# A change to a kernel

A Trainium2 kernel in raw Bass. Each change is traced through the code before it is run; then its result is given, and at the end why.

## The inputs

The reference program's inputs, by name, type and shape:

~~~text
x: float32 [1, 1024, 128]
cond_1024: float32 [1, 128]
ctx_1024: float32 [1, 6404, 128]
L0_xcond_q_mu: float32 [1, 1, 128]
L0_xcond_q_logsig: float32 [1, 1, 128]
L0_xcond_lnkv_g: float32 [128]
L0_xcond_lnkv_b: float32 [128]
L0_xcond_lnq_g: float32 [128]
L0_xcond_lnq_b: float32 [128]
L0_xcond_lnm_g: float32 [128]
L0_xcond_lnm_b: float32 [128]
L0_xcond_lnp_g: float32 [128]
L0_xcond_lnp_b: float32 [128]
L0_xcond_wk: float32 [128, 128]
L0_xcond_bk: float32 [128]
L0_xcond_wv: float32 [128, 128]
L0_xcond_bv: float32 [128]
L0_xcond_wq: float32 [128, 128]
L0_xcond_bq: float32 [128]
L0_xcond_wu: float32 [128, 128]
L0_xcond_bu: float32 [128]
L0_xcond_w1: float32 [128, 128]
L0_xcond_b1: float32 [128]
L0_xcond_w2: float32 [128, 128]
L0_xcond_b2: float32 [128]
L0_ffn_ln1_w: float32 [128]
L0_ffn_ln1_b: float32 [128]
L0_ffn_q_w: float32 [128, 128]
L0_ffn_q_b: float32 [128]
L0_ffn_k_w: float32 [128, 128]
L0_ffn_k_b: float32 [128]
L0_ffn_v_w: float32 [128, 128]
L0_ffn_v_b: float32 [128]
L0_ffn_o_w: float32 [128, 128]
L0_ffn_o_b: float32 [128]
L0_ffn_ln2_w: float32 [128]
L0_ffn_ln2_b: float32 [128]
L0_ffn_router_w: float32 [128, 16]
L0_ffn_fc1_w: float32 [16, 128, 512]
L0_ffn_fc1_b: float32 [16, 512]
L0_ffn_fc2_w: float32 [16, 512, 128]
L0_ffn_fc2_b: float32 [16, 128]
L1_xcond_ln1_w: float32 [128]
L1_xcond_ln1_b: float32 [128]
L1_xcond_ln2_w: float32 [128]
L1_xcond_ln2_b: float32 [128]
L1_xcond_Wq: float32 [1024, 128]
L1_xcond_Wkv: float32 [2048, 128]
L1_xcond_Wo: float32 [128, 1024]
L1_ffn_rW1: float32 [128, 256]
L1_ffn_rb1: float32 [256]
L1_ffn_rW2: float32 [256, 4]
L1_ffn_rb2: float32 [4]
L1_ffn_We1: float32 [4, 128, 512]
L1_ffn_be1: float32 [4, 512]
L1_ffn_We2: float32 [4, 512, 128]
L1_ffn_be2: float32 [4, 128]
~~~

## The kernel

This version passes the check below. Parts that the changes do not touch are left out, as marked.

~~~python
import concourse.bass as bass
from concourse import mybir
from contextlib import ExitStack
F32 = mybir.dt.float32
F32R = mybir.dt.float32r
BF16 = mybir.dt.bfloat16
U32 = mybir.dt.uint32
ALU = mybir.AluOpType
ACT = mybir.ActivationFunctionType
AX = mybir.AxisListType.X
ds = bass.ds
P = 128
D = 128
TOKENS = 1024
TT = TOKENS // P
# ... lines 16 to 18 left out
EPS = 1e-5
NEG = -1e30
# ... lines 21 to 26 left out
GROUP = 4
# ... lines 28 to 39 left out
E1 = 4
F1 = 512
FB1 = F1 // P
R1 = 256
RB1 = R1 // P
# ... lines 45 to 48 left out
COL_N = [1] * 16 + [RB1, E1 * FB1, E0 * FB0]
# ... lines 50 to 55 left out
        self.sem, self.total = sem, 0
    def at(self, n):
        return self.total + n
# ... lines 59 to 65 left out
        self.ps = ctx.enter_context(nc.psum_tensor("banks", [P, 8, 512], F32))
    def sb(self, name, shape, dtype=F32, ctx=None):
        self.names += 1
        return (ctx or self.ctx).enter_context(self.nc.sbuf_tensor(f"{name}_{self.names}", shape, dtype))
    def sig(self, name, again=False):
        if name not in self.signals:
            self.signals[name] = self.ended.pop() if again and self.ended else \
                Signal(self.ctx.enter_context(self.nc.semaphore(name)))
        return self.signals[name]
# ... lines 75 to 78 left out
    def col(self, name, n=0):
        at = sum(COL_N[:COLS.index(name)]) + n
        return self.cols[:, at:at + 1]
# ... lines 82 to 87 left out
def layernorm_rows(k, src, dst, gain=None, shift=None, twice=False):
    step, rooted = k.sig("norm_step"), k.sig("norm_rooted")
# ... lines 90 to 113 left out
        def _(pool):
            pool.wait_ge(step.sem, variance)
            pool.tensor_tensor(k.stat[:, 2, 0:TT], k.moments[:, 0:TT, 1], k.half[:, 0:TT],
                               ALU.pow).then_inc(rooted.sem, 1)
    rooted.total += 1
def norms_and_clears(k, once, twice, turned, queries_by_row, keys_by_row, values, zeros, mask, peaks):
    S = {name: k.sig("norms_" + name) for name in ("scaled", "rooted", "cleared", "normed", "turned", "kept", "hidden")}
# ... lines 121 to 134 left out
            v.wait_ge(S["rooted"].sem, S["rooted"].at(1))
            for t in range(TT):
                v.tensor_scalar(twice[:, t, :], k.x[:, t, :], k.moments[:, t, 0:1], k.stat[:, 2, t:t + 1], ALU.subtract,
                                ALU.mult).then_inc(S["normed"].sem, 1)
            v.wait_ge(S["turned"].sem, S["turned"].at(4))
# ... lines 140 to 142 left out
            v.wait_ge(S["rooted"].sem, S["rooted"].at(2))
# ... lines 144 to 146 left out
            last.then_inc(S["hidden"].sem, 1)
            v.wait_ge(S["hidden"].sem, S["hidden"].at(1))
            v.tensor_tensor(once[:], once[:], k.row_of_tiles("L0_ffn_o_b", TT), ALU.add).then_inc(S["hidden"].sem, 1)
        @block.tensor
        def _(pe):
            for t in range(TT):
                pe.wait_ge(S["normed"].sem, S["normed"].at(t + 1))
                pe.transpose(k.ps[:, t // 4, t % 4 * P:(t % 4 + 1) * P], twice[:, t, :],
                             k.ident[:]).then_inc(S["turned"].sem, 1)
        @block.scalar
        def _(act):
            act.wait_ge(S["turned"].sem, S["turned"].at(TT))
            act.activation(turned[:, 512:1024], k.ps[:, 1, :], ACT.Identity, bias=k.col("L0_ffn_ln1_b"),
                           scale=k.col("L0_ffn_ln1_w")).then_inc(S["kept"].sem, 1)
        @block.gpsimd
        def _(pool):
            pool.wait_ge(S["scaled"].sem, S["scaled"].at(1))
            pool.tensor_tensor(k.stat[:, 2, 0:TT], root[:, 0, 0:TT], k.half[:, 0:TT], ALU.pow).then_inc(S["rooted"].sem, 1)
            pool.memset(values[:], 0.0).then_inc(S["cleared"].sem, 1)
            pool.wait_ge(S["scaled"].sem, S["scaled"].at(2))
            pool.tensor_tensor(k.shift[:, 0:TT], root[:, 1, 0:TT], k.half[:, 0:TT], ALU.pow).then_inc(S["rooted"].sem, 1)
            pool.memset(mask[:], 0.0).then_inc(S["cleared"].sem, 1)
            pool.memset(peaks[:], NEG).then_inc(S["cleared"].sem, 1)
            pool.wait_ge(S["cleared"].sem, S["cleared"].at(5))
# ... lines 171 to 173 left out
    turned, kept = k.sig("turned"), k.sig("turned_kept")
    with k.nc.Block() as block:
        @block.tensor
        def _(pe):
            for t in range(TT):
                pe.transpose(k.ps[:, t // 4, t % 4 * P:(t % 4 + 1) * P], src[:, t, :],
                             k.ident[:]).then_inc(turned.sem, 1)
        @block.vector
        def _(v):
            v.wait_ge(turned.sem, turned.at(4))
            if gain is None:
                v.tensor_copy(dst[:, 0:512], k.ps[:, 0, :]).then_inc(kept.sem, 1)
            else:
                v.tensor_scalar(dst[:, 0:512], k.ps[:, 0, :], gain, shift, ALU.mult, ALU.add).then_inc(kept.sem, 1)
        @block.scalar
        def _(act):
            act.wait_ge(turned.sem, turned.at(TT))
            if gain is None:
                act.activation(dst[:, 512:1024], k.ps[:, 1, :], ACT.Copy).then_inc(kept.sem, 1)
            else:
                act.activation(dst[:, 512:1024], k.ps[:, 1, :], ACT.Identity, bias=shift,
                               scale=gain).then_inc(kept.sem, 1)
    turned.total += TT
    kept.total += 2
def project_rows(k, src, w, take):
    ready = k.sig("rows_ready")
    with k.nc.Block() as block:
        @block.tensor
        def _(pe):
            for t in range(TT):
                pe.matmul(k.ps[:, t // 4, t % 4 * P:(t % 4 + 1) * P], src[:, t * P:(t + 1) * P], w, start=True,
                          stop=True).then_inc(ready.sem, 1)
        @block.vector
        def _(v):
            v.wait_ge(ready.sem, ready.at(TT))
            take(v, k.ps[:, 0:2, :].rearrange("p b (t d) -> p (b t) d", d=D))
    ready.total += TT
def keep(k, v, instruction):
    k.sig("vector_step").link(v, instruction)
PIECES = CT // PREP + 1
LAG = 3
RING = 3
def slot_attention(k, A):
    nc = k.nc
    W = PREP * P
    N = CT + 1
    S = {name: k.sig("slot_" + name) for name in (
        "constants", "columns", "rows", "squares", "x", "varied", "rooted", "shifted", "normed", "turned", "kept", "keys", "high",
        "low", "scaled", "biases", "bias_kept", "transposed", "arranged", "combined", "combined_kept", "sigma", "x_varied",
        "x_rooted", "x_normed", "spread", "made", "q_varied", "q_rooted", "q_normed", "q_turned", "q_kept", "q_made", "q_high",
        "q_low", "scored", "largest", "bias", "expd", "copied", "inverted", "subbed", "weighed", "weighed_high",
        "valued", "added", "cleared", "counted", "summed", "vsum", "biased", "rows_biased", "updated", "rows_made", "m_varied", "m_rooted",
        "m_normed", "m_turned", "m_kept", "w1_made", "gelu", "w2_made", "p_varied", "p_rooted")}
    loaded = [k.sig(f"context_loaded_{n}") for n in range(PIECES)]
    halves = (range(0, 4), range(4, 8))
    columns = (slice(0, 512), slice(512, 1024))
# ... lines 230 to 234 left out
    def wait(engine, name, n):
        if n > 0:
            engine.wait_ge(S[name].sem, n)
# ... lines 238 to 242 left out
        sb = lambda name, shape, dtype=F32: k.sb(name, shape, dtype, ctx=ctx)
        k_high = sb("k_high", [P, CTX], F32R)
        k_low = sb("k_low", [P, CTX], F32R)
        rows = sb("context_rows", [P, N, D])
        slots = sb("slots", [P, TT, D])
        normed = sb("slots_normed", [P, TT, D])
        turned = sb("slots_turned", [P, TOKENS])
        hidden = sb("slots_hidden", [P, TOKENS])
        update = sb("slots_update", [P, TOKENS])
        q_high = sb("q_high", [P, TOKENS], F32R)
        q_low = sb("q_low", [P, TOKENS], F32R)
        probs = sb("slot_probs", [P, RING, TOKENS])
# ... lines 255 to 264 left out
        bias = sb("slot_key_bias", [P, 1])
# ... lines 266 to 268 left out
        both = sb("slot_row_bias", [P, D])
        bn = sb("slot_bn", [P, TT, 6])
        moments = sb("slot_moments", [P, TT, 2])
# ... lines 272 to 297 left out
                sp.dma_start(k.rows[:], A["rows"].partition_broadcast(P)).then_inc(S["rows"].sem, 16)
# ... lines 299 to 509 left out
                    done("varied", v.tensor_scalar(k.moments[0:r, a:b, 1], k.moments[0:r, a:b, 1], EPS, None, ALU.add))
# ... lines 511 to 514 left out
                    done("shifted", v.scalar_tensor_tensor(out=k.shift[0:r, a:b], in0=k.moments[0:r, a:b, 0], scalar=-1.0,
                                                           in1=k.stat[0:r, 2, a:b], op0=ALU.mult, op1=ALU.mult))
# ... lines 517 to 551 left out
                    done("bias", v.tensor_scalar(small[0:n, r, 1:2], small[0:n, r, 0:1], -SLOT_SCALE, None, ALU.mult))
# ... lines 553 to 702 left out
                            done("counted", pool.tensor_tensor(sums[0:n], sums[0:n], rows[0:n, i, :], ALU.add))
# ... lines 704 to 723 left out
    S = {name: k.sig("parts_" + name) for name in ("laid", "projected", "whole", "high", "low", "zeroed")}
# ... lines 725 to 727 left out
        def _(pool):
            pool.memset(keys_by_row[:, :, :, ONE:ONE + 1].bitcast(F32), 1.0).then_inc(S["laid"].sem, 1)
            pool.memset(values[:, :, :, HD0:HD0 + 1], 1.0).then_inc(S["laid"].sem, 1)
            pool.affine_select(out=mask[:], in_=mask[:], compare_op=ALU.is_ge, fill=NEG, base=0, pattern=[[-1, P]],
                               channel_multiplier=1).then_inc(S["laid"].sem, 1)
            pool.memset(zeros[:], 0.0).then_inc(S["zeroed"].sem, 1)
            pool.wait_ge(S["laid"].sem, S["laid"].at(3))
        @block.sync
        def _(sp):
            sp.wait_ge(S["zeroed"].sem, S["zeroed"].at(1))
            sp.dma_start(sent[0:E0 * CAP, :].rearrange("(p r) d -> p (r d)", p=P), zeros[:]) \
              .then_inc(k.sig("experts_zeroed").sem, 16)
            sp.wait_ge(k.sig("experts_zeroed").sem, 16)
        first = SQUARE.index("L0_ffn_q_w")
        assert SQUARE[first:first + 3] == ["L0_ffn_q_w", "L0_ffn_k_w", "L0_ffn_v_w"]
        halves = (slice(0, 4), slice(4, 8))
# ... lines 744 to 746 left out
        def _(pe):
            for t in range(TT):
                pe.matmul(k.ps[:, t, 0:3 * D], xaT[:, t * P:(t + 1) * P],
                          k.squares[:, first:first + 3, :].rearrange("p n d -> p (n d)"), start=True,
                          stop=True).then_inc(S["projected"].sem, 1)
# ... lines 752 to 810 left out
def causal_attention(k, hidden, xaT, spare, context, sent):
    nc = k.nc
    with ExitStack() as ctx:
# ... lines 814 to 819 left out
        probs = k.sb("causal_probs", [P, 3, GROUP, TOKENS], ctx=ctx)
# ... lines 821 to 828 left out
        S = {name: k.sig("causal_" + name, True) for name in (
            "made", "taken_vector", "taken_scalar", "piece", "peaked", "negated", "selected", "added", "kept",
            "inverted")}
# ... lines 832 to 835 left out
        place = {unit: n for n, unit in enumerate(units)}
        by_vector = [unit for unit in units if unit[0] in ("fill", "back")]
        by_scalar = [unit for unit in units if unit[0] not in ("fill", "back")]
        taken = {unit: ("taken_vector", n + 1) for n, unit in enumerate(by_vector)}
# ... lines 840 to 847 left out
        def wait(engine, name, n):
            if n > 0:
                engine.wait_ge(S[name].sem, S[name].at(n))
# ... lines 851 to 856 left out
        with nc.Block() as block:
# ... lines 858 to 886 left out
                    last.then_inc(S["added"].sem, 1)
# ... lines 888 to 958 left out
                def keep(unit, tile):
                    wait_made(act, unit)
                    act.activation(tile[:].rearrange("p (b c) -> p b c", b=2), slot(unit),
                                   ACT.Copy).then_inc(S["taken_scalar"].sem, 1)
# ... lines 963 to 981 left out
            def _(pool):
                for g in range(NG):
                    for j in range(TT):
                        wait(pool, "taken_scalar", first_score[g, j])
                        diagonal = probs[:, j % 3, :, 0:P]
                        pool.affine_select(out=diagonal, in_=diagonal, compare_op=ALU.is_ge, fill=0.0, base=0,
                                           pattern=[[0, GROUP], [1, P]],
                                           channel_multiplier=-1).then_inc(S["selected"].sem, 1)
def route(k, xt, xtT, router, weights, scatter, gather):
    nc = k.nc
    with ExitStack() as ctx:
        sb = lambda name, shape, dtype=F32: k.sb(name, shape, dtype, ctx=ctx)
        logits = sb("logits", [P, TT, E0])
        best = sb("best", [P, TT, 8])
        place = sb("best_place", [P, TT, 8], U32)
        placef = sb("best_placef", [P, TT, 2])
        probs = sb("router_probs", [P, TT, E0])
        total = sb("router_total", [P, TT, 1])
        chosen = sb("chosen", [P, TT, 2 * E0])
        before = sb("chosen_before", [P, TT + 1, 2 * E0])
# ... lines 1002 to 1006 left out
        expert = sb("expert_number", [P, E0])
# ... lines 1008 to 1010 left out
        with nc.Block() as block:
            @block.gpsimd
            def _(pool):
                pool.iota(expert[:], [[1, E0]], base=0, channel_multiplier=0,
                          allow_small_or_imprecise_dtypes=True).then_inc(made.sem, 1)
                pool.iota(spare[:], [[2 * P, TT], [1, 2]], base=E0 * CAP, channel_multiplier=2,
                          allow_small_or_imprecise_dtypes=True).then_inc(made.sem, 1)
# ... lines 1018 to 1023 left out
            def _(pe):
                pe.wait_ge(k.sig("router_loaded").sem, 16)
                for t in range(TT):
                    pe.matmul(k.ps[:, 0, t * E0:(t + 1) * E0], xtT[:, t * P:(t + 1) * P], router[:], start=True,
                              stop=True).then_inc(ready.sem, 1)
            @block.vector
            def _(v):
                v.wait_ge(ready.sem, ready.at(TT))
                keep(k, v, v.tensor_copy(logits[:].rearrange("p t e -> p (t e)"), k.ps[:, 0, 0:TT * E0]))
                for t in range(TT):
                    keep(k, v, v.max(best[:, t, :], logits[:, t, :]))
                    keep(k, v, v.max_index(place[:, t, :], best[:, t, :], logits[:, t, :]))
                keep(k, v, v.tensor_copy(placef[:], place[:, :, 0:2]))
                keep(k, v, v.tensor_tensor(probs[:], logits[:], best[:, :, 0:1].to_broadcast([P, TT, E0]),
                                           ALU.subtract))
# ... lines 1039 to 1042 left out
            def _(act):
                act.activation(probs[:], probs[:], ACT.Exp).then_inc(exp_s.sem, 1)
# ... lines 1045 to 1060 left out
        with nc.Block() as block:
            @block.tensor
            def _(pe):
                pe.matmul(k.ps[:, 1, 0:TT * 2 * E0], upper[:], chosen[:].rearrange("p t e -> p (t e)"), start=True,
                          stop=False)
                pe.matmul(k.ps[:, 1, 0:TT * 2 * E0], k.ones[:], before[:, 0:TT, :].rearrange("p t e -> p (t e)"),
                          start=False, stop=True).then_inc(ready.sem, 1)
            @block.vector
            def _(v):
                both = lambda tile: tile[:].rearrange("p t (n e) -> p t n e", n=2)
# ... lines 1071 to 1098 left out
def sixteen_experts(k, A, xt, hidden_rows, weights, scatter, gather, sent, back):
    nc = k.nc
    got = nc.dram_tensor("experts_out", [E0 * CAP, D], F32, kind="Internal").ap()
    RING = 4
    S = {name: k.sig("expert_" + name) for name in (
        "sent", "biases", "bias_scaled", "turned", "input", "up", "gelu", "down", "scaled", "stored", "combined", "summed")}
    ROWS_IN = [k.sig(f"expert_rows_{n}") for n in range(E0 // RING)]
    BACK = [k.sig(f"expert_back_{t}") for t in range(TT)]
    LOADED = [k.sig(f"expert_loaded_{r}") for r in range(RING)]
    with ExitStack() as ctx:
        rows = k.sb("expert_rows", [P, E0, D], ctx=ctx)
        inputs = k.sb("expert_inputs_turned", [P, E0, P], ctx=ctx)
        w1 = k.sb("expert_w1", [P, RING, F0], ctx=ctx)
        w2 = k.sb("expert_w2", [P, RING, FB0, D], ctx=ctx)
        b2 = k.sb("expert_b2", [P, E0, D], ctx=ctx)
        hidden = k.sb("expert_hidden", [P, 2, FB0, P], ctx=ctx)
# ... lines 1115 to 1121 left out
            def _(sp):
                for half in range(2):
                    experts = slice(half * E0 // 2, (half + 1) * E0 // 2)
                    sp.dma_start(b2[:, experts, :], A["fc2_b"][experts, :].partition_broadcast(P)) \
                      .then_inc(S["biases"].sem, 16)
                for e in range(RING):
                    load(sp, e, e)
            @block.vector
            def _(v):
                v.wait_ge(S["biases"].sem, 2 * 16)
                v.tensor_scalar(b2[:], b2[:], KEEP, None, ALU.mult).then_inc(S["bias_scaled"].sem, 1)
                v.wait_ge(S["bias_scaled"].sem, S["bias_scaled"].at(1))
                v.tensor_tensor(k.x[:], k.x[:], hidden_rows[:], ALU.add).then_inc(S["summed"].sem, 1)
                for part in (k.zT[:, 0:LAT0], k.zT[:, REST0:KEYS]):
                    v.tensor_scalar(part, part, k.col("L1_xcond_ln1_w"), k.col("L1_xcond_ln1_b"), ALU.mult,
                                    ALU.add).then_inc(S["summed"].sem, 1)
                v.wait_ge(S["summed"].sem, S["summed"].at(3))
            @block.gpsimd
            def _(pool):
                for t in range(TT):
                    for n in range(2):
                        pool.indirect_dma_start(
                            out=sent, out_offset=bass.IndirectOffsetOnAxis(ap=scatter[:, t, n:n + 1], axis=0),
                            in_=xt[:, t, :], in_offset=None).then_inc(S["sent"].sem, 16)
                pool.wait_ge(S["sent"].sem, 2 * TT * 16)
# ... lines 1147 to 1154 left out
        def turn_rows(pe):
            for e in range(E0):
                pe.wait_ge(ROWS_IN[e // RING].sem, 16 * RING)
                pe.transpose(k.ps[:, e // 4, e % 4 * P:(e % 4 + 1) * P], rows[:, e, :], k.ident[:]) \
                  .then_inc(S["turned"].sem, 1)
            pe.wait_ge(S["input"].sem, S["input"].at(4))
        def keep_turned(copy, engine, banks):
            for b in banks:
                engine.wait_ge(S["turned"].sem, S["turned"].at(4 * b + 4))
                copy(inputs[:, 4 * b:4 * b + 4, :].rearrange("p e c -> p (e c)"), k.ps[:, b, :]) \
                    .then_inc(S["input"].sem, 1)
        def tensor_step(pe, e, r, q):
            if isinstance(e, int):
                pe.wait_ge(LOADED[q].sem, (e // RING + 1) * 2 * 16)
            else:
                pe.wait_ge(LOADED[q].sem, (e - q) * (2 * 16 // RING) + 2 * 16)
            if not early(e):
                pe.wait_ge(S["gelu"].sem, S["gelu"].at(-1) + e)
# ... lines 1173 to 1175 left out
            last.then_inc(S["up"].sem, 1)
            if not (isinstance(e, int) and e == 0):
                down(pe, e - 1, 1 - r, (q - 1) % RING)
        def down(pe, e, r, q):
            pe.wait_ge(S["gelu"].sem, S["gelu"].at(1) + e)
# ... lines 1181 to 1185 left out
            last.then_inc(S["down"].sem, 1)
        def vector_step(v, e, r, q):
            v.wait_ge(S["down"].sem, S["down"].at(1) + e)
# ... lines 1189 to 1191 left out
        def scalar_step(act, e, r, q):
            act.wait_ge(S["up"].sem, S["up"].at(1) + e)
            if not early(e):
                act.wait_ge(S["down"].sem, S["down"].at(-1) + e)
            for f in range(FB0):
                last = act.activation(hidden[:, r, f, :], k.ps[:, 4 + r, f * P:(f + 1) * P], ACT.Gelu,
                                      bias=k.cols[:, ds(e * FB0 + sum(COL_N[:-1]) + f, 1)])
            last.then_inc(S["gelu"].sem, 1)
        with nc.Block() as block:
            @block.sync
            def _(sp):
                for e in range(E0):
                    sp.dma_start(rows[:, e, :], sent[e * CAP:(e + 1) * CAP, :])\
                      .then_inc(ROWS_IN[e // RING].sem, 16)
                with sp.Fori(1, E0 // RING) as m:
                    for q in range(RING):
                        sp.wait_ge(S["down"].sem, S["down"].at(q + 1 - RING) + m * RING)
                        load(sp, m * RING + q, q)
            @block.tensor
            def _(pe):
                turn_rows(pe)
                run(pe, tensor_step)
                down(pe, E0 - 1, (E0 - 1) % 2, RING - 1)
# ... lines 1215 to 1226 left out
            def _(act):
                keep_turned(lambda to, bank: act.activation(to, bank, ACT.Copy), act, (2, 3))
                run(act, scalar_step)
            @block.gpsimd
            def _(pool):
                for m in range(E0 // RING):
                    a = m * RING
                    pool.wait_ge(S["scaled"].sem, S["scaled"].at(a + RING))
                    pool.dma_start(got[a * CAP:(a + RING) * CAP, :].rearrange("(e p) d -> p e d", p=CAP),
                                   result[:, a:a + RING, :]).then_inc(S["stored"].sem, 16)
                pool.wait_ge(S["stored"].sem, 16 * E0 // RING)
# ... lines 1238 to 1245 left out
def causal_layer(k, A):
    with ExitStack() as outer:
        hidden = k.sb("hidden", [P, TT, D], ctx=outer)
        normed = k.sb("hidden_normed", [P, TT, D], ctx=outer)
        sent = k.nc.dram_tensor("experts_in", [E0 * CAP + 2 * TOKENS, D], F32, kind="Internal").ap()
        turned = k.sb("hidden_turned", [P, TOKENS], ctx=outer)
        router = k.sb("router", [P, E0], ctx=outer)
        with ExitStack() as ctx:
            context = k.sb("attention_context", [P, TT, D], ctx=ctx)
            with k.nc.Block() as block:
                @block.sync
                def _(sp):
                    sp.dma_start(router[:], A["router0"]).then_inc(k.sig("router_loaded").sem, 16)
            causal_attention(k, hidden, turned, normed, context, sent)
            transpose_rows(k, context, turned)
        def take_output(v, rows):
            keep(k, v, v.tensor_tensor(hidden[:], hidden[:], rows, ALU.add))
        project_rows(k, turned, k.square("L0_ffn_o_w"), take_output)
        layernorm_rows(k, hidden[:], normed[:], gain=k.row("L0_ffn_ln2_w"), shift=k.row("L0_ffn_ln2_b"))
        transpose_rows(k, normed, turned)
        with ExitStack() as ctx:
            weights = k.sb("expert_weights", [P, TT, 2], ctx=ctx)
            scatter = k.sb("scatter_rows", [P, TT, 2], U32, ctx=ctx)
            gather = k.sb("gather_rows", [P, TT, 2], U32, ctx=ctx)
# ... lines 1270 to 1279 stand in the diff
        y = sb("dense_turned", [P, TOKENS])
# ... lines 1281 to 1287 stand in the diff
        logits = sb("dense_logits", [P, TT, 8])
        best = sb("dense_best", [P, TT, 8])
        place = sb("dense_place", [P, TT, 8], U32)
        placef = sb("dense_placef", [P, TT, 2])
        probs = sb("dense_probs", [P, TT, E1])
# ... lines 1293 to 1426 stand in the diff
        layernorm_rows(k, k.x[:], normed[:], twice=True)
        transpose_rows(k, normed, k.zT[:, LAT0:REST0], k.col("L1_xcond_ln2_w"), k.col("L1_xcond_ln2_b"))
    with k.nc.Block() as block:
        @block.vector
        def _(v):
            modulation, lat = k.stat[:, 0, 0:1], k.zT[:, LAT0:REST0]
            keep(k, v, v.tensor_scalar(modulation, k.col("cond_1024"), 1.0, None, ALU.add))
            keep(k, v, v.tensor_scalar(lat, lat, modulation, k.col("cond_1024"), ALU.mult, ALU.add))
PAIRS = H1 // 2
HALVES = 2 * PAIRS
TQ = TT // 2
HALF = TQ * P
BLOCK = 4 * P
BLOCKS = -(-KEYS // BLOCK)
LAST = BLOCKS - 1
TILES = KEYS // P
# ... lines 1443 to 1486 left out
                    order += [("add", h - 1, i) for i in tiles_of(LAST)]
                    order.append(("evacuate", h - 1))
            elif s == LAST:
                adds = [("add", h, i) for i in tiles_of(s - 1)]
# ... lines 1491 to 1499 left out
                order += produce + [("add", h, i) for i in tiles_of(s - 1)]
# ... lines 1501 to 1511 left out
    order += [("add", h, i) for i in tiles_of(LAST)]
# ... lines 1513 to 1515 left out
def perceiver_attention(k, A, rows):
    nc = k.nc
    S = {name: k.sig("pair_" + name, True) for name in (
        "cleared", "weights_even", "weights_odd", "wo_even", "wo_odd", "made", "expd", "high", "low", "valued", "qhigh", "qlow", "shifted", "filled", "peaked",
        "largest", "negated", "added", "summed", "pooled", "denominated", "inverted", "evacuated", "scaled", "joined")}
# ... lines 1521 to 1523 left out
    place = {e: n for n, e in enumerate(entries)}
# ... lines 1525 to 1541 left out
    with ExitStack() as ctx:
# ... lines 1543 to 1549 left out
        probs = k.sb("pair_probs", [P, 2, 4, 2, HALF], ctx=ctx)
        total = k.sb("pair_total", [P, 2, HALF], ctx=ctx)
# ... lines 1552 to 1565 left out
        def wait(engine, name, n):
            if n > 0:
                engine.wait_ge(S[name].sem, S[name].at(n))
# ... lines 1569 to 1588 left out
            def _(v):
                v.memset(one_rows[:].bitcast(F32), 0.0).then_inc(S["cleared"].sem, 1)
                v.memset(peak[:], 0.0).then_inc(S["cleared"].sem, 1)
                wait(v, "cleared", 2)
                for row in (0, HD1):
                    v.memset(one_rows[row:row + 1].bitcast(F32), 1.0).then_inc(S["cleared"].sem, 1)
                wait(v, "cleared", 4)
        with nc.Block() as block:
# ... lines 1597 to 1614 left out
            def _(pe):
# ... lines 1616 to 1669 left out
                def scores(e, h, i, f):
# ... lines 1671 to 1677 left out
                    r, columns = ring_of(h // 2, i // 4), slice(i % 4 * P, i % 4 * P + n)
# ... lines 1679 to 1800 left out
            def _(v):
                def read_fill(f):
                    h, b, t = f[1:]
                    if h == 0:
                        wait(v, "filled", 2 * fill_number[f] + 2)
                        v.reduce_max(peaks[:, :, t, b], first_banks(f)[:, :, 0:width(b)],
                                     axis=AX).then_inc(S["peaked"].sem, 2)
                        return
                    for head in range(2):
# ... lines 1810 to 1812 left out
                        v.reduce_max(peaks[:, head, t, b:b + 1], fill_bank(f, head)[:, 0:width(b)],
                                     axis=AX).then_inc(S["peaked"].sem, 1)
                def add_sums(e, h, s, part):
# ... lines 1816 to 1818 left out
                    if s == 0 and part == "first":
                        if h:
                            wait(v, "pooled", number["pool", h - 1, LAST, "second"])
                        v.tensor_copy(total[:], probs_of(h, i)).then_inc(S["summed"].sem, 1)
                        return
                    wait(v, "summed", number[e] - 1)
                    both = slice(0, 1 if part == "second" and s < LAST else 2)
                    v.tensor_tensor(total[0:n, both], total[0:n, both], probs_of(h, i)[0:n, both],
                                    ALU.add).then_inc(S["summed"].sem, 1)
                for e in order:
                    if e[0] == "queries":
                        h = e[1]
                        wait(v, "qhigh", number[e])
                        v.tensor_tensor(q_low[h % 2][:], slot(e)[:, 0, :], q_high[h % 2][:].bitcast(F32),
                                        ALU.subtract).then_inc(S["qlow"].sem, 1)
                    elif e[0] == "produce":
                        kg, kb = e[1:3]
                        if kg is not None:
                            wait(v, "high", highs[e])
                            r = ring_of(kg, kb)
                            v.tensor_tensor(k_low[:, r, 0:width(kb)], slot(e)[:, 0, 0:width(kb)],
                                            k_high[:, r, 0:width(kb)].bitcast(F32), ALU.subtract).then_inc(S["low"].sem, 1)
# ... lines 1841 to 1845 left out
                    elif e[0] == "peak":
# ... lines 1847 to 1850 left out
                        v.reduce_max(peak_columns, peaks[:], axis=AX).then_inc(S["largest"].sem, 1)
                        wait(v, "largest", h + 1)
                        v.tensor_scalar(peak_columns, peak_columns, -1.0, None, ALU.mult).then_inc(S["negated"].sem, 1)
                    elif e[0] == "sum":
                        add_sums(e, *e[1:])
                    elif e[0] == "invert":
# ... lines 1857 to 1859 left out
                        v.reciprocal(part, part).then_inc(S["inverted"].sem, 1)
# ... lines 1861 to 1869 left out
            def _(pool):
                def add_sums(e, h, s, part):
# ... lines 1872 to 1876 left out
                    if s == LAST and part == "second":
                        wait(pool, "summed", number["sum", h, LAST, "second"])
                        wait(pool, "pooled", n - 1)
                        pool.tensor_tensor(pooled[:, 1:3], pooled[:, 1:3], total[:], ALU.add).then_inc(S["pooled"].sem, 1)
                        return
                    wait(pool, "summed", number["sum", h, s, "second"])
                    if s == LAST:
                        wait(pool, "expd", scored[h, 4 * s + 1])
# ... lines 1885 to 1888 left out
                    if part == "second":
                        wait(pool, "expd", scored[h, 4 * s + 3])
# ... lines 1891 to 1894 left out
                    wait(pool, "expd", scored[h, 4 * s + 2])
# ... lines 1896 to 1903 left out
                for e in order:
                    if e[0] == "pool":
                        add_sums(e, *e[1:])
                    elif e[0] == "scale":
# ... lines 1908 to 1910 left out
                        pool.tensor_tensor(raw[:], raw[:], inverse[:], ALU.mult).then_inc(S["scaled"].sem, 1)
def build(nc, A, out, stages=(1, 2, 3, 4)):
    with ExitStack() as ctx:
        k = Core(nc, ctx)
        k.cols = k.sb("column_parameters", [P, sum(COL_N)])
        k.ident = k.sb("identity", [P, P])
        k.ones = k.sb("ones", [P, P])
        k.half = k.sb("minus_half", [P, CT])
        k.stat = k.sb("row_statistics", [P, 3, CT + 1])
        k.bn = k.sb("row_bn_stats", [P, CT + 1, 6])
        k.moments = k.sb("row_moments", [P, CT + 1, 2])
        k.shift = k.sb("row_shift", [P, CT + 1])
        k.x = k.sb("x_rows", [P, TT, D])
        k.zT = k.sb("keys_normed_turned", [P, KEYS])
        with ExitStack() as first:
            k.rows = k.sb("row_parameters", [P, len(ROWS), D], ctx=first)
            k.squares = k.sb("square_weights", [P, len(SQUARE), D], ctx=first)
            slot_attention(k, A)
            if 2 in stages:
                causal_layer(k, A)
        if 3 in stages:
# ... lines 1932 to 1944 stand in the diff
    from concourse.bass_utils import run_bass_kernel_spmd
    a = {name: np.asarray(value) for name, value in inputs.items()}
    def heads(w, n):
        t = w.reshape(n, HD1, D).transpose(0, 2, 1)
        return np.concatenate([t, t], axis=2)
    laid = {
        "x": a["x"],
        "ctx_1024": a["ctx_1024"],
        "cols": np.concatenate([a[name].reshape(n, P) for name, n in zip(COLS, COL_N)]).T,
        "rows": np.stack([a[name].reshape(D) for name in ROWS]),
        "squares": np.stack([a[name] for name in SQUARE], axis=1),
        "router0": a["L0_ffn_router_w"],
        "fc1": a["L0_ffn_fc1_w"],
        "fc2": a["L0_ffn_fc2_w"].reshape(E0, FB0, P, D).transpose(0, 2, 1, 3),
        "fc2_b": a["L0_ffn_fc2_b"],
        "wq": heads(a["L1_xcond_Wq"], H1),
        "wk": a["L1_xcond_Wkv"][0:H1 * HD1].reshape(H1 // 2, 2 * HD1, D).transpose(0, 2, 1),
        "wv": a["L1_xcond_Wkv"][H1 * HD1:].reshape(H1 // 2, 2 * HD1, D).transpose(0, 2, 1),
        "wo": np.concatenate([a["L1_xcond_Wo"].T.reshape(H1, HD1, D)] * 2, axis=1),
# ... lines 1964 to 1981 left out
~~~

## The check

Each version is built for the chip and then run in the instruction-level simulator with its race detector on. The run must end, and the outputs must be finite and agree with the reference within bounds. A version can fail by a data race, a semaphore race, a deadlock, NaN or inf, wrong values, a read of memory that it has not written, or a refusal by the build. The simulator fills memory that was never written with NaN and refuses most reads of bytes that still belong to an earlier tile. The race detector takes semaphore waits and drains, with what follows from them, as order. Queue order serves between TensorE's matmuls and transposes, except in the row-tile case below; on another engine it does not order a compute instruction's write after an earlier compute instruction's read, whatever the distance. It also counts as data races, when nothing orders them, two engines on one PSUM bank and 32-partition quadrant, reads included; two matmuls from different row tiles of one tiling mode into one bank and quadrant; and two Pool instructions in which different Q7 cores both read or both write the same 16 partitions, the cores being counted from each operand's start partition. A wait on an engine's compute instruction covers its earlier compute instructions. Most reads of SBUF or PSUM bytes last written under another tensor's name are refused, padding included.

## Change 1, to the kernel above

~~~diff
--- before.py
+++ after.py
@@ -1270,10 +1270,17 @@
             back = k.sb("experts_back", [P, TT, 2, D], ctx=ctx)
             route(k, normed, turned, router, weights, scatter, gather)
             sixteen_experts(k, A, normed, hidden, weights, scatter, gather, sent, back)
-def dense_experts(k, A):
+def dense_experts(k, A, out):
     nc = k.nc
-    S = {name: k.sig("dense_" + name) for name in (
-        "loaded", "router_up", "router_gelu", "router_down", "up", "gelu", "down", "added", "counted")}
+    S = {name: k.sig("dense_" + name, True) for name in (
+        "router_loaded", "up_loaded", "down_loaded", "numbered", "varied", "rooted", "normed", "turned", "kept_scalar",
+        "kept_vector", "router_up", "router_gelu", "router_down", "taken", "shifted", "expd", "up", "gelu", "down", "added",
+        "stored")}
+    halves = (range(0, TT // 2), range(TT // 2, TT))
+    columns = (slice(0, 512), slice(512, 1024))
+    def wait(engine, name, n):
+        if n > 0:
+            engine.wait_ge(S[name].sem, S[name].at(n))
     with ExitStack() as ctx:
         sb = lambda name, shape, dtype=F32: k.sb(name, shape, dtype, ctx=ctx)
         normed = sb("dense_normed", [P, TT, D])
@@ -1281,7 +1288,7 @@
         rw1 = sb("router_w1", [P, R1])
         rw2 = sb("router_w2", [P, RB1, E1])
         rb2 = sb("router_b2", [P, E1])
-        be2 = sb("dense_b2", [E1, D])
+        be2 = sb("dense_b2", [P, E1, D])
         w1 = sb("dense_w1", [P, E1, F1])
         w2 = sb("dense_w2", [P, E1, FB1, D])
         hidden = sb("dense_hidden", [P, 2, FB1, TOKENS])
@@ -1293,134 +1300,160 @@
         total = sb("dense_total", [P, TT, 1])
         chosen = sb("dense_chosen", [P, 2, TT, E1])
         expert = sb("dense_expert", [P, E1])
-        weights_t = sb("dense_weights_turned", [E1, TOKENS])
+        both = lambda tile: tile.rearrange("p (b c) -> p b c", b=2)
         with nc.Block() as block:
             @block.sync
             def _(sp):
-                for tile, source in ((rw1[:], A["rW1"]), (rw2[:], A["rW2"]),
-                                     (rb2[:], A["rb2"][0].partition_broadcast(P)), (be2[:], A["be2"]),
-                                     (w1[:], A["We1"].rearrange("e d f -> d e f")),
-                                     (w2[:], A["We2"].rearrange("e p f d -> p e f d"))):
-                    sp.dma_start(tile, source).then_inc(S["loaded"].sem, 16)
-            @block.gpsimd
-            def _(pool):
-                pool.iota(expert[:], [[1, E1]], base=0, channel_multiplier=0,
-                          allow_small_or_imprecise_dtypes=True).then_inc(S["counted"].sem, 1)
-        layernorm_rows(k, k.x[:], normed[:])
-        transpose_rows(k, normed, y)
-        LOADED = 6 * 16
-        with nc.Block() as block:
+                for tile, source in ((rw1[:], A["rW1"]), (rw2[:], A["rW2"]), (rb2[:], A["rb2"][0].partition_broadcast(P)),
+                                     (be2[:], A["be2"].partition_broadcast(P))):
+                    sp.dma_start(tile, source).then_inc(S["router_loaded"].sem, 16)
+                sp.dma_start(w1[:], A["We1"].rearrange("e d f -> d e f")).then_inc(S["up_loaded"].sem, 16)
+                sp.dma_start(w2[:], A["We2"].rearrange("e p f d -> p e f d")).then_inc(S["down_loaded"].sem, 16)
+                rows = out[0].rearrange("(t p) d -> p t d", p=P)
+                for t in range(0, TT, 2):
+                    wait(sp, "added", TT * (E1 - 1) + t + 2)
+                    sp.dma_start(rows[:, t:t + 2, :], k.x[:, t:t + 2, :]).then_inc(S["stored"].sem, 16)
+                wait(sp, "stored", 16 * TT // 2)
             @block.tensor
             def _(pe):
-                pe.wait_ge(S["loaded"].sem, LOADED)
-                for f in range(RB1):
+                def up(e, f):
+                    n = FB1 * e + f
+                    if n < 2:
+                        wait(pe, "router_gelu", n + 1)
+                    else:
+                        wait(pe, "gelu", n - 1)
                     for c in range(2):
-                        pe.matmul(k.ps[:, 2 * f + c, :], rw1[:, f * P:(f + 1) * P], y[:, c * 512:(c + 1) * 512],
-                                  start=True, stop=True).then_inc(S["router_up"].sem, 1)
-                pe.wait_ge(S["router_gelu"].sem, RB1)
-                for t in range(TT):
-                    for f in range(RB1):
-                        last = pe.matmul(k.ps[:, 4, t * E1:(t + 1) * E1], hidden[:, 0, f, t * P:(t + 1) * P],
-                                         rw2[:, f, :], start=f == 0, stop=f == RB1 - 1)
-                last.then_inc(S["router_down"].sem, 1)
-            @block.scalar
-            def _(act):
-                for f in range(RB1):
-                    act.wait_ge(S["router_up"].sem, 2 * f + 2)
-                    act.activation(hidden[:, 0, f, :].rearrange("p (b c) -> p b c", b=2), k.ps[:, 2 * f:2 * f + 2, :],
-                                   ACT.Gelu, bias=k.col("L1_ffn_rb1", f)).then_inc(S["router_gelu"].sem, 1)
-            @block.vector
-            def _(v):
-                keep(k, v, v.memset(logits[:], NEG))
-                v.wait_ge(S["loaded"].sem, LOADED)
-                v.wait_ge(S["router_down"].sem, 1)
-                keep(k, v, v.tensor_tensor(logits[:, :, 0:E1],
-                                           k.ps[:, 4, 0:TT * E1].rearrange("p (t e) -> p t e", e=E1),
-                                           rb2[:].unsqueeze(1).to_broadcast([P, TT, E1]), ALU.add))
-                for t in range(TT):
-                    keep(k, v, v.max(best[:, t, :], logits[:, t, :]))
-                    keep(k, v, v.max_index(place[:, t, :], best[:, t, :], logits[:, t, :]))
-                keep(k, v, v.tensor_copy(placef[:], place[:, :, 0:2]))
-                keep(k, v, v.tensor_tensor(probs[:], logits[:, :, 0:E1], best[:, :, 0:1].to_broadcast([P, TT, E1]),
-                                           ALU.subtract))
-                for n in range(2):
-                    keep(k, v, v.tensor_tensor(chosen[:, n], expert[:].unsqueeze(1).to_broadcast([P, TT, E1]),
-                                               placef[:, :, n:n + 1].to_broadcast([P, TT, E1]), ALU.is_equal))
-                keep(k, v, v.tensor_tensor(chosen[:, 0], chosen[:, 0], chosen[:, 1], ALU.add))
-        with nc.Block() as block:
-            @block.scalar
-            def _(act):
-                act.activation(probs[:], probs[:], ACT.Exp).then_inc(S["counted"].sem, 1)
-            @block.vector
-            def _(v):
-                v.wait_ge(S["counted"].sem, 2)
-                keep(k, v, v.reduce_sum(total[:].squeeze(2), probs[:], axis=AX))
-                keep(k, v, v.reciprocal(total[:], total[:]))
-                keep(k, v, v.tensor_tensor(probs[:], probs[:], total[:].to_broadcast([P, TT, E1]), ALU.mult))
-                keep(k, v, v.tensor_tensor(probs[:], probs[:], chosen[:, 0], ALU.mult))
-        with nc.Block() as block:
-            @block.tensor
-            def _(pe):
-                for t in range(TT):
-                    pe.transpose(k.ps[0:E1, t // 4, t % 4 * P:(t % 4 + 1) * P], probs[:, t, :],
-                                 k.ident[:]).then_inc(S["down"].sem, 1)
-            @block.vector
-            def _(v):
-                v.wait_ge(S["down"].sem, TT)
-                keep(k, v, v.tensor_copy(weights_t[:].rearrange("e (b c) -> e b c", b=2), k.ps[0:E1, 0:2, :]))
-        S["down"].total += TT
-        def take_bias(v, rows):
-            keep(k, v, v.tensor_tensor(k.x[:], k.x[:], rows, ALU.add))
-        project_rows(k, weights_t, be2[:], take_bias)
-        with nc.Block() as block:
-            @block.tensor
-            def _(pe):
-                def up(e):
-                    for f in range(FB1):
-                        n = FB1 * e + f
-                        if n >= 2:
-                            pe.wait_ge(S["gelu"].sem, n - 1)
-                        for c in range(2):
-                            last = pe.matmul(k.ps[:, 2 * (f % 2) + c, :], w1[:, e, f * P:(f + 1) * P],
-                                             y[:, c * 512:(c + 1) * 512], start=True, stop=True)
-                        last.then_inc(S["up"].sem, 1)
+                        last = pe.matmul(k.ps[:, 2 * (f % 2) + c, :], w1[:, e, f * P:(f + 1) * P], y[:, columns[c]], start=True,
+                                         stop=True)
+                    last.then_inc(S["up"].sem, 1)
                 def down(e):
-                    pe.wait_ge(S["gelu"].sem, FB1 * (e + 1))
+                    wait(pe, "gelu", FB1 * (e + 1))
+                    if e == 0:
+                        wait(pe, "down_loaded", 16)
+                        wait(pe, "taken", 1)
                     if e >= 2:
-                        pe.wait_ge(S["added"].sem, TT * (e - 1))
+                        wait(pe, "added", TT * (e - 1))
                     for t in range(TT):
                         for f in range(FB1):
                             last = pe.matmul(k.ps[:, 4 + 2 * (e % 2) + t // 4, t % 4 * P:(t % 4 + 1) * P],
                                              hidden[:, e % 2, f, t * P:(t + 1) * P], w2[:, e, f, :], start=f == 0,
                                              stop=f == FB1 - 1)
-                        if t % 4 == 3:
-                            last.then_inc(S["down"].sem, 1)
-                up(0)
+                        last.then_inc(S["down"].sem, 1)
+                for h in range(2):
+                    wait(pe, "normed", h + 1)
+                    for t in halves[h]:
+                        last = pe.transpose(k.ps[:, 6 + h, t % 4 * P:(t % 4 + 1) * P], normed[:, t, :], k.ident[:])
+                    last.then_inc(S["turned"].sem, 1)
+                wait(pe, "router_loaded", 4 * 16)
+                for c in range(2):
+                    wait(pe, ("kept_scalar", "kept_vector")[c], 1)
+                    for f in range(RB1):
+                        pe.matmul(k.ps[:, 2 * f + c, :], rw1[:, f * P:(f + 1) * P], y[:, columns[c]], start=True,
+                                  stop=True).then_inc(S["router_up"].sem, 1)
+                wait(pe, "up_loaded", 16)
+                up(0, 0)
+                wait(pe, "router_gelu", RB1)
+                for t in range(TT):
+                    for f in range(RB1):
+                        last = pe.matmul(k.ps[:, 4, t * E1:(t + 1) * E1], hidden[:, 1, f, t * P:(t + 1) * P], rw2[:, f, :],
+                                         start=f == 0, stop=f == RB1 - 1)
+                last.then_inc(S["router_down"].sem, 1)
+                for f in range(1, FB1):
+                    up(0, f)
                 for e in range(1, E1):
-                    up(e)
+                    for f in range(FB1):
+                        up(e, f)
                     down(e - 1)
                 down(E1 - 1)
             @block.scalar
             def _(act):
+                wait(act, "turned", 1)
+                act.activation(y[:, columns[0]], k.ps[:, 6, :], ACT.Copy).then_inc(S["kept_scalar"].sem, 1)
+                for f in range(RB1):
+                    wait(act, "router_up", RB1 + f + 1)
+                    act.activation(both(hidden[:, 1, f, :]), k.ps[:, 2 * f:2 * f + 2, :], ACT.Gelu,
+                                   bias=k.col("L1_ffn_rb1", f)).then_inc(S["router_gelu"].sem, 1)
                 for e in range(E1):
+                    if e == 1:
+                        wait(act, "router_down", 1)
+                    if e == 2:
+                        wait(act, "shifted", 1)
+                        act.activation(probs[:], probs[:], ACT.Exp).then_inc(S["expd"].sem, 1)
                     for f in range(FB1):
-                        act.wait_ge(S["up"].sem, FB1 * e + f + 1)
+                        wait(act, "up", FB1 * e + f + 1)
                         if e >= 2:
-                            act.wait_ge(S["down"].sem, S["down"].at(2 * (e - 1)))
-                        act.activation(hidden[:, e % 2, f, :].rearrange("p (b c) -> p b c", b=2),
-                                       k.ps[:, 2 * (f % 2):2 * (f % 2) + 2, :], ACT.Gelu,
+                            wait(act, "down", TT * (e - 1))
+                        act.activation(both(hidden[:, e % 2, f, :]), k.ps[:, 2 * (f % 2):2 * (f % 2) + 2, :], ACT.Gelu,
                                        bias=k.col("L1_ffn_be1", e * FB1 + f)).then_inc(S["gelu"].sem, 1)
             @block.vector
             def _(v):
+                for h in range(2):
+                    a, b = halves[h][0], halves[h][-1] + 1
+                    for t in halves[h]:
+                        last = v.bn_stats(k.bn[:, t, :], k.x[:, t, :])
+                    keep(k, v, last)
+                    for t in halves[h]:
+                        last = v.bn_aggr(k.moments[:, t, :], k.bn[:, t, :])
+                    keep(k, v, last)
+                    v.tensor_scalar(k.moments[:, a:b, 1], k.moments[:, a:b, 1], EPS, None, ALU.add).then_inc(S["varied"].sem, 1)
+                for h in range(2):
+                    wait(v, "rooted", h + 1)
+                    for t in halves[h]:
+                        last = v.tensor_scalar(normed[:, t, :], k.x[:, t, :], k.moments[:, t, 0:1], k.stat[:, 2, t:t + 1],
+                                               ALU.subtract, ALU.mult)
+                    last.then_inc(S["normed"].sem, 1)
+                keep(k, v, v.memset(logits[:], NEG))
+                wait(v, "turned", 2)
+                v.tensor_copy(y[:, columns[1]], k.ps[:, 7, :]).then_inc(S["kept_vector"].sem, 1)
+                wait(v, "router_loaded", 4 * 16)
+                wait(v, "router_down", 1)
+                last = v.tensor_tensor(logits[:, :, 0:E1], k.ps[:, 4, 0:TT * E1].rearrange("p (t e) -> p t e", e=E1),
+                                       rb2[:].unsqueeze(1).to_broadcast([P, TT, E1]), ALU.add)
+                last.then_inc(S["taken"].sem, 1)
+                wait(v, "taken", 1)
+                for t in range(TT):
+                    last = v.max(best[:, t, :], logits[:, t, :])
+                keep(k, v, last)
+                v.tensor_tensor(probs[:], logits[:, :, 0:E1], best[:, :, 0:1].to_broadcast([P, TT, E1]),
+                                ALU.subtract).then_inc(S["shifted"].sem, 1)
+                for t in range(TT):
+                    last = v.max_index(place[:, t, :], best[:, t, :], logits[:, t, :])
+                keep(k, v, last)
+                keep(k, v, v.tensor_copy(placef[:], place[:, :, 0:2]))
+                wait(v, "numbered", 1)
+                for n in range(2):
+                    last = v.tensor_tensor(chosen[:, n], expert[:].unsqueeze(1).to_broadcast([P, TT, E1]),
+                                           placef[:, :, n:n + 1].to_broadcast([P, TT, E1]), ALU.is_equal)
+                keep(k, v, last)
+                keep(k, v, v.tensor_tensor(chosen[:, 0], chosen[:, 0], chosen[:, 1], ALU.add))
+                wait(v, "expd", 1)
+                keep(k, v, v.reduce_sum(total[:].squeeze(2), probs[:], axis=AX))
+                keep(k, v, v.reciprocal(total[:], total[:]))
+                keep(k, v, v.tensor_tensor(probs[:], probs[:], total[:].to_broadcast([P, TT, E1]), ALU.mult))
+                keep(k, v, v.tensor_tensor(probs[:], probs[:], chosen[:, 0], ALU.mult))
                 for e in range(E1):
                     for t in range(TT):
-                        v.wait_ge(S["down"].sem, S["down"].at(2 * e + t // 4 + 1))
+                        last = v.scalar_tensor_tensor(out=k.x[:, t, :], in0=be2[:, e, :], scalar=probs[:, t, e:e + 1],
+                                                      in1=k.x[:, t, :], op0=ALU.mult, op1=ALU.add)
+                    keep(k, v, last)
+                for e in range(E1):
+                    for t in range(TT):
+                        wait(v, "down", TT * e + t + 1)
                         if e:
-                            v.wait_ge(S["added"].sem, TT * (e - 1) + t + 1)
+                            wait(v, "added", TT * (e - 1) + t + 1)
                         v.scalar_tensor_tensor(out=k.x[:, t, :],
                                                in0=k.ps[:, 4 + 2 * (e % 2) + t // 4, t % 4 * P:(t % 4 + 1) * P],
                                                scalar=probs[:, t, e:e + 1], in1=k.x[:, t, :], op0=ALU.mult,
                                                op1=ALU.add).then_inc(S["added"].sem, 1)
+            @block.gpsimd
+            def _(pool):
+                pool.iota(expert[:], [[1, E1]], base=0, channel_multiplier=0,
+                          allow_small_or_imprecise_dtypes=True).then_inc(S["numbered"].sem, 1)
+                for h in range(2):
+                    a, b = halves[h][0], halves[h][-1] + 1
+                    wait(pool, "varied", h + 1)
+                    pool.tensor_tensor(k.stat[:, 2, a:b], k.moments[:, a:b, 1], k.half[:, 0:b - a],
+                                       ALU.pow).then_inc(S["rooted"].sem, 1)
 def latents_turned(k):
     with ExitStack() as ctx:
         normed = k.sb("latents_normed", [P, TT, D], ctx=ctx)
@@ -1932,13 +1965,7 @@
             latents_turned(k)
             perceiver_attention(k, A, k.x)
         if 4 in stages:
-            dense_experts(k, A)
-        stored = k.sig("stored")
-        with nc.Block() as block:
-            @block.sync
-            def _(sp):
-                sp.dma_start(out[0].rearrange("(t p) d -> p t d", p=P), k.x[:]).then_inc(stored.sem, 16)
-                sp.wait_ge(stored.sem, 16)
+            dense_experts(k, A, out)
 def kernel(**inputs):
     import numpy as np
     import concourse.bacc as bacc
~~~

### Trace

1. The diff, hunk by hunk.
- Hunk 1: `dense_experts` gains `out`. It takes 21 reused signals (`again=True`), `halves`, `columns` and a `wait` relative to `.at`.
- Hunk 2: `be2` becomes `[P, E1, D]`, loaded with `partition_broadcast`.
- Hunk 3: `weights_t`, `layernorm_rows`, `transpose_rows`, `project_rows` and the separate blocks go, and one block holds everything. Transposes go to banks 6 and 7, router-up to banks 0 to 3, router-down to bank 4 reading `hidden[:, 1]`. `down` increments once per tile instead of once per four tiles. Vector waits on `TT * e + t + 1`. The bias is added through `be2`, and stores come from the sync queue.
- Hunk 4: the final store block in `build` goes, and `out` is passed in.

2. Normalisation. Does each stage wait for its writer? `bn_stats` and `bn_aggr` per half end in `keep`. The body of `link` is left out; `keep` links the instruction to `vector_step`. `varied` reaches 1 and then 2, and the pool waits `wait(pool, "varied", h + 1)`. For h=0 the pool reads `moments[:, 0:4, 1]` while Vector writes `moments[:, 4:8]`, which are different bytes. Vector waits on `rooted` at h+1 before reading `stat[:, 2, t]`. That wait follows `varied`, so the `bn_aggr` means are covered as well. PE waits on `normed` at h+1 before transposing that half. The chain is closed link by link.

3. Transposes and `y`. h=0 writes bank 6 at columns 0, 128, 256, 384 and gives `turned`=1. h=1 writes bank 7 and gives `turned`=2. Scalar reads bank 6 after `turned` 1, while PE can only be writing bank 7. Vector reads bank 7 after `turned` 2. PE waits on `kept_scalar` before reading `y[:, 0:512]` and on `kept_vector` before `y[:, 512:1024]`. Banks 6 and 7 are next written by `down(1)`, which comes after both waits in the PE stream. All of `y` is written under its own name before it is read.

4. Router up. The order is (c0,f0) bank 0, count 1; (c0,f1) bank 2, count 2; (c1,f0) bank 1, count 3; (c1,f1) bank 3, count 4. Scalar f=0 waits for `RB1 + f + 1` = 3 and reads banks 0 and 1 while PE may write bank 3. Scalar f=1 waits for 4 and reads banks 2 and 3. `up(0, 0)` has n=0, waits for `router_gelu` 1 and overwrites banks 0 and 1 after that read. `up(0, 1)` waits for `router_gelu` 2 before banks 2 and 3. The `router_loaded` wait is 4·16 = 64 for four DMAs, the full count. These waits order the banks.

5. Router down and `hidden[:, 1]`. PE waits for `router_gelu` 2, then runs eight groups into bank 4, columns 4t to 4t+4. Each group starts and stops before the next begins, so no partial sum is open when a `start` clears the bits. Scalar overwrites `hidden[:, 1]` at e=1 only after `wait(act, "router_down", 1)`. Vector reads bank 4 after `router_down` 1 and increments `taken`. `down(0)` waits on `wait(pe, "taken", 1)` before it writes bank 4, and that line protects the logits.

6. Up and gelu ring. n=2 waits for `gelu` 1 and writes banks 0 and 1, last read by gelu n=0. n=9 (e=2, f=1) waits for `gelu` 8, the n=7 read of banks 2 and 3. n=15 waits for 14. Scalar at e=2 waits for `down` 8 before overwriting `hidden[:, 0]`, and at e=3 for `down` 16. Each `down(e)` now gives 8 increments, so the counts agree.

7. Can the waits form a cycle? PE order is up0, up1, down0, up2, down1, up3, down2, down3. Scalar e=2 needs `shifted` (needs only `router_down`), `up` 9 and `down` 8. `down(0)` needs `gelu` 4, `down_loaded` and `taken`, all earlier. Vector waits on `expd`, issued after gelu n=7, which needs `up` 8, issued before `down(0)`. `down(2)` needs `added` 8, which needs `expd` and `down` 1 to 8. Every wait points backwards and none blocks for ever.

8. `probs`. Vector writes it and increments `shifted`, Scalar waits and exponentiates, and Vector waits on `expd` before `reduce_sum`. The `max_index` instructions read `best` after the `keep` on the last `max`. The two `chosen` writes follow `numbered`. In the bias loop each `scalar_tensor_tensor` has two SBUF inputs starting at partition 0, and each expert's round ends in `keep`. The earlier reads of `k.x` by the `normed` instructions are covered by the later `keep` on the memset.

9. Down against the Vector adds. PE, e=0: t=0 writes bank `4 + 0 + 0` = 4, columns 0:128, and `last.then_inc(S["down"].sem, 1)` now gives 1. t=1, 2, 3 write bank 4, columns 128:256, 256:384, 384:512, giving 2, 3, 4. t=4 to 7 write bank 5. Vector, e=0, t=0: `wait(v, "down", TT * e + t + 1)` waits for 1 and reads bank 4, columns 0:128, all 128 partitions. Is that read ordered against the matmuls of t=1 to 3 into bank 4? The wait at 1 covers PE only up to tile 0. The loop `for t in range(TT)` in `down` holds no wait on `added`.

10. Does another wait cover it for e=0? Before the loop Vector waited on `expd`, which follows Scalar's waits: `up` 8, `router_down` 1 and `shifted`. `up` 8 precedes `down(0)` in PE order, and the Exp is issued before the `down` 8 wait in the f loop. So no earlier wait reaches any part of `down(0)`. In the other direction, PE first waits on `added` in `down(2)`, after all of `down(0)`. The removed wait `2 * e + t // 4 + 1`, with the increment under `if t % 4 == 3`, released a bank only once it was complete. The Trainium skill, "PSUM — Partial Sum Buffer", states that two engines on one bank and quadrant collide even at disjoint columns. The check counts that as a data race. The read at t=0 and the writes at t=1 to 3 are unordered in bank 4.

11. Other trips. e=1, t=5 waits for 14 and reads bank 7, unordered against t=6 and 7. e=3, t=6 waits for 31, unordered against t=7 in bank 7. Only t=3 and t=7 are clean, for example e=3, t=7 at 32. In `down(3)` PE needs `gelu` 16 and `added` 16, and Vector can already be waiting at 25 when tile 0 finishes, so an overlap in time is also likely there.

12. Stores. t=0 waits for `added` 26, the e=3 adds of tiles 0 and 1; t=6 waits for 32. Later adds touch other tiles of `k.x`. `stored` ends at 16·8//2 = 64 for four DMAs, which matches. `be2` grows to 2048 bytes a partition while the 4096 bytes of `weights_t` go. The definitions of `A["be2"]` and `ended` are left out.

13. Weighing. Steps 2 to 8 and 12 close. Steps 9 to 11 show a pair that no wait orders on any schedule: the Vector read of bank 4 after `down` 1 against the matmuls of tiles 1 to 3, repeated for every expert. The forecast is a data race on a PSUM bank, first in `down(0)` and at the latest in `down(3)`.

Verdict before the run: it fails with a data race (chance of passing: 5 in 100).

### Result

The version failed with a data race.

~~~text
PsumBankConflict: PSUM bank conflict (core 0): DVE READ(banks) and the earlier PE WRITE(banks) both use PSUM bank 4, partitions 0-31, and nothing orders them: the earlier instruction is PE instruction #15116 and engine DVE is only synchronized with PE instructions through #15104.
Prior Instruction I-41980 :  PE Matmult out=[dt.float32@banks_set+2432:[[4096, 128], [1, 128]]] in=[dt.float32@dense_w2_118_set+384:[[2048, 128], [1, 128]], dt.float32@dense_hidden_119_set+3456:[[8192, 128], [1, 128]]] start_tensor_calc=False stop_tensor_calc=True tile_size=(128, 128) tile_position=(0, 0)  update:S[slot_kept]++1
Current Instruction I-42288 : DVE TensorScalarPtr wait:S[slot_kept]>=12 out=[dt.float32@x_rows_9_set:[[1024, 128], [1, 128]]] in=[dt.float32@banks_set+2048:[[4096, 128], [1, 128]], dt.float32@dense_probs_124_set:[[32, 128], [1, 1]], dt.float32@x_rows_9_set:[[1024, 128], [1, 128]]] op0=AluOpType.mult reverse0=False op1=AluOpType.add reverse1=False apply_transpose=False is_tensor_scalar_addr=False is_scalar_tensor_tensor=True is_tensor_tensor_scan=False negate_second_output=False  update:S[slot_turned]++1
~~~

## Trying a fix

Steps 9 and 10 found it. The matmul at 2432 is expert 0's tile 3, #15116; the read at 2048 is tile 0, synchronized through #15104, three tiles of four matmuls earlier. Vector's wait must cover the whole bank; PE's per-tile increments can stay.

~~~diff
--- before.py
+++ after.py
@@ -1439,5 +1439,5 @@
                 for e in range(E1):
                     for t in range(TT):
-                        wait(v, "down", TT * e + t + 1)
+                        wait(v, "down", TT * e + t // 4 * 4 + 4)
                         if e:
                             wait(v, "added", TT * (e - 1) + t + 1)
~~~

For each expert the wait becomes 8e + 4 for tiles 0 to 3 and 8e + 8 for tiles 4 to 7, so each bank is complete before its first read. PE's next writes there follow the `added` wait in `down(e + 2)`. No cycle appears, since no `down` call waits inside its tile loop; Scalar's counts and the allocations stay unchanged. The remaining risk is a later fault hidden by this one, perhaps in left-out `link` or signal code. Chance of passing: 91 in 100.

The patched version passed the check.

The pass confirms that with the bank-wide wait no reported conflict remains; the patched version was not run on a chip. The patch cures the fault and keeps the increment per tile, though Vector now waits only for multiples of four. It gives up the adds of a bank's first tiles beside its later matmuls. Waits on `added` between the tiles of `down` are another place, untested. The doubt about `link` rested on left-out lines.

## Why change 1 failed

The rule is one engine at a time per PSUM bank and quadrant, even at disjoint columns; it comes from the check and from the Trainium skill, "PSUM — Partial Sum Buffer". Before the change, `if t % 4 == 3` and the wait `2 * e + t // 4 + 1` protected these lines.

A chip would be harmed when the accesses overlap: that page reports `PSUM_COLLISION` and mostly wrong reads (not run on a chip).

The trace in hindsight. Step 9 decided it, and step 10 ruled out other waits; both hold. The further conflicts of step 11 are the same fault; the run stopped at the first, and the patched version's bank-wide wait removes them all. Steps 2 and 8 rested on the left-out body of `link`, and step 12 on the left-out `A["be2"]` and `ended`. The patched version keeps those lines, which settles these doubts for the simulator only.

To carry over. When a change makes a matmul signal finer, per tile instead of per bank, work out the PSUM bank of each tile. Check that every matmul into the bank and quadrants that the reader touches is either covered by the reader's wait or ordered after the read, whatever the columns.
